# A change to a kernel

A Trainium2 kernel in raw Bass. Each change is traced through the code before it is run; then its result is given, and at the end why.

## The reference

~~~python
import numpy as np
import jax
import jax.numpy as jnp
def _softmax(x, axis=-1):
    return jax.nn.softmax(x, axis=axis)
def _gelu(x):
    return jax.nn.gelu(x, approximate=True)
def _silu(x):
    return jax.nn.silu(x)
def _sigmoid(x):
    return jax.nn.sigmoid(x)
def _layernorm(x, axis=-1, eps=1e-05):
    m = jnp.mean(x, axis=axis, keepdims=True)
    v = jnp.var(x, axis=axis, keepdims=True)
    return (x - m) / jnp.sqrt(v + eps)
def _scatter_add(tgt, idx, src, axis=0):
    return tgt.at[idx].add(src)
def _segment_sum(src, seg, n):
    return jax.ops.segment_sum(src, seg, n)
kernel_name = 'mk_seq_postln_d1_jaxref_r4_f06ab0'
def setup_inputs(seed: int=0):
    np.random.seed(seed)
    _w = jnp.asarray
    def _L0_attn_setup():
        import jax, jax.numpy as jnp
        import numpy as np
        D_MODEL = 256
        D_STATE = 128
        BATCH = 16
        SEQ = 512
        LN_EPS = 1e-05
        key = jax.random.key(seed)
        ks = jax.random.split(key, 4)
        x = jax.random.normal(ks[0], (BATCH, SEQ, D_MODEL), dtype=jnp.float32)
        A = jax.random.normal(ks[1], (D_STATE, D_STATE), dtype=jnp.float32) * 0.01
        B = jax.random.normal(ks[2], (D_STATE, D_MODEL), dtype=jnp.float32) * 0.01
        C = jax.random.normal(ks[3], (D_MODEL, D_STATE), dtype=jnp.float32) * 0.01
        D = jnp.ones((D_MODEL,), dtype=jnp.float32)
        gamma = jnp.ones((D_MODEL,), dtype=jnp.float32)
        beta = jnp.zeros((D_MODEL,), dtype=jnp.float32)
        return {'x': x, 'A': A, 'B': B, 'C': C, 'D': D, 'gamma': gamma, 'beta': beta}
    _L0_attn_in = _L0_attn_setup()
    def _L0_ffn_setup():
        import jax, jax.numpy as jnp
        import numpy as np
        B, S, H = (2, 1024, 256)
        I = 128
        E = 8
        TOPK = 2
        NGROUP = 2
        TOPK_GROUP = 1
        ROUTED_SCALE = 1.0
        def _silu(x):
            return x * jax.nn.sigmoid(x)
        key = jax.random.key(seed)
        ks = jax.random.split(key, 9)
        def w(k, shape, s=0.05):
            return jax.random.normal(k, shape, dtype=jnp.float32) * s
        return {'hidden_states': jax.random.normal(ks[0], (B, S, H), dtype=jnp.float32), 'router_weight': w(ks[1], (E, H)), 'correction_bias': w(ks[2], (E,)), 'w_gate': w(ks[3], (E, H, I)), 'w_up': w(ks[4], (E, H, I)), 'w_down': w(ks[5], (E, I, H)), 'sw_gate': w(ks[6], (H, I)), 'sw_up': w(ks[7], (H, I)), 'sw_down': w(ks[8], (I, H))}
    _L0_ffn_in = _L0_ffn_setup()
    _d = {'L0_attn_x': _L0_attn_in['x'], 'L0_attn_A': _L0_attn_in['A'], 'L0_attn_B': _L0_attn_in['B'], 'L0_attn_C': _L0_attn_in['C'], 'L0_attn_D': _L0_attn_in['D'], 'L0_attn_gamma': _L0_attn_in['gamma'], 'L0_attn_beta': _L0_attn_in['beta'], 'L0_ffn_router_weight': _L0_ffn_in['router_weight'], 'L0_ffn_correction_bias': _L0_ffn_in['correction_bias'], 'L0_ffn_w_gate': _L0_ffn_in['w_gate'], 'L0_ffn_w_up': _L0_ffn_in['w_up'], 'L0_ffn_w_down': _L0_ffn_in['w_down'], 'L0_ffn_sw_gate': _L0_ffn_in['sw_gate'], 'L0_ffn_sw_up': _L0_ffn_in['sw_up'], 'L0_ffn_sw_down': _L0_ffn_in['sw_down']}
    _x0 = _d['L0_attn_x']
    _d['L0_attn_x'] = jax.random.normal(jax.random.fold_in(jax.random.key(seed), 1), (2, 2048, 256), dtype=_x0.dtype)
    del _x0
    return _d
def reference(L0_attn_x, L0_attn_A, L0_attn_B, L0_attn_C, L0_attn_D, L0_attn_gamma, L0_attn_beta, L0_ffn_router_weight, L0_ffn_correction_bias, L0_ffn_w_gate, L0_ffn_w_up, L0_ffn_w_down, L0_ffn_sw_gate, L0_ffn_sw_up, L0_ffn_sw_down):
    def _L0_attn_ref(x, A, B, C, D, gamma, beta):
        import jax, jax.numpy as jnp
        import numpy as np
        D_MODEL = 256
        D_STATE = 128
        BATCH = 16
        SEQ = 512
        LN_EPS = 1e-05
        bsz, seq, dm = x.shape
        xB = jnp.einsum('bsd,nd->bsn', x, B)
        def step(state, xb_t):
            state = jnp.tanh(state @ A.T + xb_t)
            return (state, state)
        init = jnp.zeros((bsz, A.shape[0]), dtype=x.dtype)
        _, states = jax.lax.scan(step, init, jnp.swapaxes(xB, 0, 1))
        states = jnp.swapaxes(states, 0, 1)
        out = jnp.einsum('bsn,dn->bsd', states, C) + D * x
        y = out + x
        mu = jnp.mean(y, axis=-1, keepdims=True)
        var = jnp.mean(jnp.square(y - mu), axis=-1, keepdims=True)
        return (y - mu) * jax.lax.rsqrt(var + LN_EPS) * gamma + beta
    def _L0_ffn_ref(hidden_states, router_weight, correction_bias, w_gate, w_up, w_down, sw_gate, sw_up, sw_down):
        import jax, jax.numpy as jnp
        import numpy as np
        B, S, H = (2, 1024, 256)
        I = 128
        E = 8
        TOPK = 2
        NGROUP = 2
        TOPK_GROUP = 1
        ROUTED_SCALE = 1.0
        def _silu(x):
            return x * jax.nn.sigmoid(x)
        b, s, h = hidden_states.shape
        x = hidden_states.reshape(-1, h)
        logits = x @ router_weight.T
        scores = jax.nn.sigmoid(logits)
        scores_for_choice = scores + correction_bias[None, :]
        e_per_g = E // NGROUP
        group_scores = jax.lax.top_k(scores_for_choice.reshape(-1, NGROUP, e_per_g), 2)[0].sum(-1)
        group_idx = jax.lax.top_k(group_scores, TOPK_GROUP)[1]
        group_mask = jax.nn.one_hot(group_idx, NGROUP, dtype=scores.dtype).sum(1)
        score_mask = jnp.repeat(group_mask, e_per_g, axis=1)
        masked = jnp.where(score_mask > 0, scores_for_choice, 0.0)
        topk_idx = jax.lax.top_k(masked, TOPK)[1]
        topk_w = jnp.take_along_axis(scores, topk_idx, axis=1)
        topk_w = topk_w / (topk_w.sum(-1, keepdims=True) + 1e-20)
        topk_w = topk_w * ROUTED_SCALE
        comb = (jax.nn.one_hot(topk_idx, E, dtype=x.dtype) * topk_w[..., None]).sum(1)
        g = jnp.einsum('th,ehi->tei', x, w_gate)
        u = jnp.einsum('th,ehi->tei', x, w_up)
        y = jnp.einsum('tei,eih->teh', _silu(g) * u, w_down)
        routed = jnp.einsum('teh,te->th', y, comb).reshape(b, s, h)
        shared = _silu(hidden_states @ sw_gate) * (hidden_states @ sw_up) @ sw_down
        return routed + shared
    x = L0_attn_x
    x = _layernorm(x + _L0_attn_ref(x, L0_attn_A, L0_attn_B, L0_attn_C, L0_attn_D, L0_attn_gamma, L0_attn_beta), axis=-1)
    x = _layernorm(x + _L0_ffn_ref(x, L0_ffn_router_weight, L0_ffn_correction_bias, L0_ffn_w_gate, L0_ffn_w_up, L0_ffn_w_down, L0_ffn_sw_gate, L0_ffn_sw_up, L0_ffn_sw_down), axis=-1)
    return x
_drawn_inputs = setup_inputs
def setup_inputs(seed=0):
    import zlib
    import numpy as np
    out = dict(_drawn_inputs(seed))
    spreads = {'L0_attn_D': (1.0, 0.2), 'L0_attn_gamma': (1.0, 0.2), 'L0_attn_beta': (0.0, 0.1)}
    factors = {'L0_attn_A': 8.0, 'L0_attn_B': 6.224, 'L0_attn_C': 5.965}
    for name, (base, spread) in spreads.items():
        noise = np.random.default_rng([zlib.crc32(name.encode()), seed]).standard_normal(out[name].shape)
        drawn = base * np.exp(spread * noise) if base else spread * noise
        out[name] = jnp.asarray(drawn.astype(out[name].dtype))
    for name, factor in factors.items():
        out[name] = (out[name] * factor).astype(out[name].dtype)
    return out
~~~

## The kernel

This version passes the check below. Parts that the changes do not touch are left out, as marked.

~~~python
from contextlib import ExitStack
import concourse.bass as bass
from concourse import mybir
ALU = mybir.AluOpType
ACT = mybir.ActivationFunctionType
F32 = mybir.dt.float32
F16 = mybir.dt.float16
I32 = mybir.dt.int32
AX_X = mybir.AxisListType.X
RMAX = bass.bass_isa.ReduceOp.max
P = 128
LN_EPS = 1e-5
MET = 2.0 ** -20
def ssm_moe_kernel(nc, x, A, B, C, D, gamma, beta, router_weight, correction_bias,
                   w_gate, w_up, w_down, sw_gate, sw_up, sw_down, comb_dram, out):
    NB, S, DM = x.shape
    NS = A.shape[0]
    E, _, I = w_gate.shape
    KT = DM // P
    L = NB * S // P
    NCH = P // NB
    WARM = 4
    T4 = 4
    G = L // T4
    GT = T4 * P
    E1 = E + 1
    EPG = E // 2
    assert NS == P and I == P and DM == 2 * P and L % (2 * T4) == 0
    XS = 2.0 ** 11
    WTOP = 14
    with ExitStack() as ctx:
        def sb(name, shape, dt=F32):
            return ctx.enter_context(nc.sbuf_tensor(name, shape, dt))
        def sem(name):
            return ctx.enter_context(nc.semaphore(name))
        xres = sb("xres", [P, L, DM])
        xskip = sb("xskip", [P, L, DM])
        xT = sb("xT", [P, KT, L, P])
        states = sb("states", [P, L, P])
        run_state = sb("run_state", [P, 2, P])
        seed = sb("seed", [P, NB, NCH])
# ... lines 42 to 51 left out
        AT = sb("AT", [P, NS])
        BT = sb("BT", [P, KT, NS])
        CT = sb("CT", [P, KT, P])
# ... lines 55 to 101 left out
        bank = [ctx.enter_context(nc.psum_tensor(f"bank{i}", [P, 512], F32)) for i in range(8)]
# ... lines 103 to 116 left out
        skip_done, res_done = sem("skip_done"), sem("res_done")
        wmax_part, wmax_known, wstep, weights_ready = sem("wmax_part"), sem("wmax_known"), sem("wstep"), sem("weights_ready")
        w_high = [sem(f"w_high{i}") for i in range(5)]
        def ahead_sems(prefix):
            names = ("c_done y1_done st1_done mv1_done scaled1 z1_done st2_done mv2_done x2_ready "
                     "rstd1_ready rstd2_ready x2_turned x2_high x2_low logits_done th_done choice_step route_step").split()
            return {name: sem(prefix + name) for name in names}
        main, again = ahead_sems(""), ahead_sems("again_")
        again_up, again_rstd_step = sem("again_up"), sem("again_rstd_step")
        states_high, states_low, rstd_step, rstd3_ready = sem("states_high"), sem("states_low"), sem("rstd_step"), sem("rstd3_ready")
        comb_turned, combT_ready, comb_written = sem("comb_turned"), sem("combT_ready"), sem("comb_written")
        comb_in = [sem(f"comb_in{e}") for e in range(E)]
        up_done, silu_done, gu_done, h_done, h_high, h_low, down_done = (
            sem("up_done"), sem("silu_done"), sem("gu_done"), sem("h_done"),
            sem("h_high"), sem("h_low"), sem("down_done"))
        last_down = sem("last_down")
        z2_done, st3_done, mv3_done, out_ready, out_sent = (
            sem("z2_done"), sem("st3_done"), sem("mv3_done"), sem("out_ready"), sem("out_sent"))
        x_dram = x.rearrange("b s d -> (b s) d").rearrange("(p l) d -> p l d", l=L)
        out_dram = out.rearrange("b s d -> (b s) d").rearrange("(p l) d -> p l d", l=L)
        chunks = [L // T4 - 1] + list(range(L // T4 - 1))
        pairs = [c * T4 // 2 + j for c in chunks for j in range(T4 // 2)]
        WEIGHT_LOADS = [
            (w_gate.rearrange("e (k p) i -> p (e k) i", p=P), wg[:, 1:E1, :, :].rearrange("p e k i -> p (e k) i"),
             sw_gate.rearrange("(k p) i -> p k i", p=P), wg[:, 0, :, :]),
            (w_up.rearrange("e (k p) i -> p (e k) i", p=P), wu[:, 1:E1, :, :].rearrange("p e k i -> p (e k) i"),
             sw_up.rearrange("(k p) i -> p k i", p=P), wu[:, 0, :, :]),
            (w_down.rearrange("e i d -> i e d"), wd[:, 1:E1, :], sw_down, wd[:, 0, :])]
        NVEC = 3
        FIRST = 2
        HALVES = 2 * (len(pairs) - FIRST)
        PE_AT = {1: (0, 0), 2: (0, 1), 4: (1, 0), 5: (1, 1), 16: (4, 0), 17: (4, 1), 20: (5, 0), 21: (5, 1),
                 24: (6, 0), 25: (6, 1)}
        ACT_AT = {18: 5, 22: 6, 26: 7}
        UP_FROM = 26
        NUP = 2 * 3 * KT
        CHOICE_STEPS, STEPS = 10, 6
        block = ctx.enter_context(nc.Block())
        @block.sync
        def _(sp):
            def load_x(n):
                parts = [(0, 2, x_in[chunks[n]]), (2, 4, x_rest)] if n == 0 else [(0, 4, x_in[chunks[n]])]
                for t0, t1, arrived in parts:
                    part = slice(chunks[n] * T4 + t0, chunks[n] * T4 + t1)
                    sp.dma_start(xres[:, part, :], x_dram[:, part, :]).then_inc(arrived, 16)
            def load_weights(i):
                routed, to_routed, shared, to_shared = WEIGHT_LOADS[i]
                sp.dma_start(to_routed, routed).then_inc(w_in[i], 16)
                sp.dma_start(to_shared, shared).then_inc(w_in[i], 16)
            sp.dma_start(A_sb[:, :], A).then_inc(AB_in, 16)
            sp.dma_start(B_sb[:, :], B).then_inc(AB_in, 16)
            load_x(0)
            load_x(1)
            sp.dma_start(C_sb[:, :, :], C.rearrange("(k p) n -> p k n", p=P)).then_inc(Cr_in, 16)
            sp.dma_start(rw_sb[:, :], router_weight).then_inc(Cr_in, 16)
            sp.dma_start(D_bc[:, :], D.partition_broadcast(P)).then_inc(D_in, 16)
            load_x(2)
            load_weights(0)
            load_x(3)
            load_x(4)
            load_weights(1)
            load_x(5)
            load_weights(2)
            load_x(6)
# ... lines 181 to 184 left out
            def send(tile, count):
                sp.wait_ge(out_ready, tile + count)
                sp.dma_start(out_dram[:, bass.ds(tile, count), :], xskip[:, bass.ds(tile, count), :]).then_inc(out_sent, 16)
            def spread_comb(g):
                sp.wait_ge(combT_ready, g + 1)
                there = comb_dram[:, bass.ds(g * GT, GT)]
                sp.dma_start(there, combT[:, :]).then_inc(comb_written, 16)
                sp.wait_ge(comb_written, (g + 1) * 16)
                for e in range(E):
                    if not isinstance(g, int):
                        sp.wait_ge(h_done, (g - 1) * E + (e + 1))
                    sp.dma_start(comb_all[:, e, :], comb_dram[e, bass.ds(g * GT, GT)].partition_broadcast(P)
                                 ).then_inc(comb_in[e], 16)
# ... lines 198 to 205 left out
        def _(pe):
# ... lines 207 to 209 left out
            for k in range(KT):
                last = pe.transpose(ps_mats[0][:, (k + 1) * P:(k + 2) * P], B_sb[:, k * P:(k + 1) * P], ident[:, :])
            last.then_inc(AB_turned, 1)
            def turn_Cr():
                pe.wait_ge(Cr_in, 16 * 2)
                for k in range(KT):
                    pe.transpose(ps_mats[1][:, k * P:(k + 1) * P], C_sb[:, k, :], ident[:, :])
                for k in range(KT):
                    last = pe.transpose(ps_mats[1][:, KT * P + k * E:KT * P + (k + 1) * E], rw_sb[:, k * P:(k + 1) * P],
                                        ident[0:E, 0:E])
                last.then_inc(Cr_turned, 1)
            def turn_x(n, k):
                pair = pairs[n]
                pe.wait_ge(x_rest if n == 1 else x_in[pair * 2 // T4], 16)
                for j in range(2):
                    last = pe.transpose(ps_xT[(2 * n + k) % 4][:, j * P:(j + 1) * P],
                                        xres[:, pair * 2 + j, k * P:(k + 1) * P], ident[:, :])
                last.then_inc(xT_turned, 1)
            def drive(s, tile):
                if s % 2 == 0 and s < 2 * FIRST:
                    pe.wait_ge(xT_first, s + 2)
                elif s % 2 == 0 and s < L:
                    pe.wait_ge(xT_done, s - 2 * FIRST + 2)
                for k in range(KT):
                    pe.matmul(ps_scan[s % 2][:, 0:P], BT[:, k, :], xT[:, k, tile, :], start=(k == 0), stop=False)
            def scan_step(s, tiles, before):
                if s:
                    pe.wait_ge(scan_tanh, s)
                pe.matmul(ps_scan[s % 2][:, 0:P], AT[:, :], before, start=False, stop=True).then_inc(scan_mm, 1)
                if s + 1 < len(tiles):
                    drive(s + 1, tiles[s + 1])
            for n in range(FIRST):
                for k in range(KT):
                    turn_x(n, k)
            pe.wait_ge(AB_done, 1)
            pe.wait_ge(seed_clear, 2)
            seeds = seed[:, :, :].rearrange("p b c -> p (b c)")
            tiles = list(range(L - WARM, L)) + 2 * list(range(L))
            drive(0, tiles[0])
            for s in range(WARM + L):
                scan_step(s, tiles, seeds if s in (0, WARM) else run_state[:, (s - 1) % 2, :])
                if s < HALVES:
                    turn_x(FIRST + s // 2, s % 2)
                if s == WARM:
                    turn_Cr()
            def piece(e, g, par, sems, halves=(0, 1)):
                for half in halves:
                    if e in (0, 1):
                        if half == 0 and e == 1:
                            pe.wait_ge(sems["y1_done"], g * 2 + 1)
                        elif half == 0 and (not isinstance(g, int) or g):
                            pe.wait_ge(sems["th_done"], g)
                        elif half == 0:
                            pe.wait_ge(Cr_done, 2)
                        dst = ps_misc[:, half * DM:(half + 1) * DM]
                        t = 2 * e + half
                        if isinstance(g, int) and g == 0:
                            last = pe.matmul(dst, states[:, t, :], CT[:, :, :].rearrange("p k d -> p (k d)"),
                                             start=True, stop=True)
                        else:
                            pe.wait_ge(states_low, g)
                            for m, (ps, pc) in enumerate(((0, 0), (0, 1), (1, 0))):
                                last = pe.matmul(dst, states16[:, ps, t, :], C16[:, pc, :, :].rearrange("p k d -> p (k d)"),
                                                 start=(m == 0), stop=(m == 2))
                        last.then_inc(sems["c_done"], 1)
                    elif e in (4, 5):
                        if half == 0 and e == 4:
                            pe.wait_ge(sems["x2_ready"], g * T4 + 2)
                        elif half == 0:
                            pe.wait_ge(sems["x2_low"], g * 2 + 1)
                        for j in range(2):
                            pe.transpose(ps_misc[:, (half * 2 + j) * P:(half * 2 + j + 1) * P],
                                         x2[:, par, 2 * (e - 4) + j, half * P:(half + 1) * P],
                                         ident[:, :]).then_inc(sems["x2_turned"], 1)
                    elif e == 6:
                        if half == 0:
                            pe.wait_ge(sems["x2_low"], g * 2 + 2)
                        for t in (2 * half, 2 * half + 1):
                            n = 0
                            for px, pw in ((0, 0), (0, 1), (1, 0)):
                                for k in range(KT):
                                    last = pe.matmul(ps_misc[:, t * E:(t + 1) * E], x2T[:, par, px, k, t * P:(t + 1) * P],
                                                     rw16[:, pw, k, :], start=(n == 0), stop=(n == 3 * KT - 1))
                                    n += 1
                            last.then_inc(sems["logits_done"], 1)
            def up_products(e, par, b, of=range(NUP)):
                for n in of:
                    ps, w = ((ps_g[b], wg16), (ps_u[b], wu16))[n // (NUP // 2)]
                    m = n % (NUP // 2)
                    pw, px = ((0, 0), (0, 1), (1, 0))[m % 3]
                    last = pe.matmul(ps[:, :], w[:, pw, e, m // 3, :], x2T[:, par, px, m // 3, :],
                                     start=(m == 0), stop=(m == NUP // 2 - 1))
                return last
            def up(g, e, par, b):
                n = g * E1 + e
                if not isinstance(n, int) or n >= 2:
                    pe.wait_ge(gu_done, n - 1)
                if e == 0:
                    pe.wait_ge(main["x2_low"], g * 2 + 2)
                up_products(e, par, b).then_inc(up_done, 1)
            def early_up(n):
                last = up_products(n // NUP, 0, n // NUP, of=(n % NUP,))
                if n % NUP == NUP - 1:
                    last.then_inc(up_done, 1)
            n_up = 0
            for i in range(L):
                s = WARM + L + i
                scan_step(s, tiles, seeds if i == 0 else states[:, i - 1, :])
                if i in PE_AT:
                    e, half = PE_AT[i]
                    piece(e, 0, 0, main, halves=(half,))
                if i == UP_FROM:
                    pe.wait_ge(weights_ready, 4)
                if i >= UP_FROM:
                    for n in (n_up, n_up + 1):
                        early_up(n)
                    n_up += 2
            for n in range(n_up, 2 * NUP):
                early_up(n)
            pe.wait_ge(met_known, 1)
            runs_met = pe.value_load(met[0:1, 0:1], min_val=0, max_val=1)
            with pe.If(runs_met == 0):
                with pe.Fori(0, NCH) as c:
                    with pe.Fori(0, L // 2) as l:
                        for j in range(2):
                            for k in range(KT):
                                pe.matmul(ps_scan[j][:, 0:NB], BT[:, k, :],
                                                 xT[:, k, l * 2 + j, :].rearrange("p (b c) -> p c b", b=NB)[:, c, :],
                                                 start=(k == 0), stop=False)
                            pe.wait_ge(fb_tanh, c * L + l * 2 + (j + 1))
                            pe.matmul(ps_scan[j][:, 0:NB], AT[:, :], fb_state[:, 1 - j, :],
                                      start=False, stop=True).then_inc(fb_mm, 1)
                pe.wait_ge(fb_kept, NCH * L)
                for e in range(E1):
                    piece(e, 0, 0, again)
                for e in range(2):
                    up_products(e, 0, e).then_inc(again_up, 1)
                pe.wait_ge(again["route_step"], STEPS)
            def turn_comb(g):
                pe.wait_ge(main["route_step"], (g + 1) * STEPS)
                if not isinstance(g, int) or g:
                    pe.wait_ge(combT_ready, g)
                for t in range(T4):
                    last = pe.transpose(ps_comb[0:E, t * P:(t + 1) * P], comb[:, t, :], ident[:, :])
                last.then_inc(comb_turned, 1)
            def down_product(e, t, m, start=False):
                ph, pw = ((0, 0), (0, 1), (1, 0))[m]
                return pe.matmul(ps_y[t // 2][:, (t % 2) * DM:(t % 2 + 1) * DM],
                                 h16[:, e % 3, ph, t * P:(t + 1) * P], wd16[:, pw, e, :],
                                 start=start, stop=(e == E1 - 1 and m == 2), skip_group_check=True)
            def down(g, e):
                pe.wait_ge(h_low, g * E1 + (e + 1))
                if e == 0 and (not isinstance(g, int) or g):
                    pe.wait_ge(z2_done, 2 * g)
                for t in range(T4):
                    for m in range(3):
                        last = down_product(e, t, m, start=(e == 0 and t % 2 == 0 and m == 0))
                last.then_inc(down_done, 1)
            def group(g, par, first=False, final=False):
                for e in range(E1):
                    b = (par + e) % 2
                    if e < E1 - 1:
                        if e or not first:
                            up(g, e + 1, par, 1 - b)
                    elif not final:
                        up(g + 1, 0, 1 - par, 1 - b)
                        turn_comb(g + 1)
                    if e:
                        down(g, e - 1)
                    elif not first:
                        down(g - 1, E1 - 1)
                    if not final:
                        piece(e, g + 1, 1 - par, main)
            turn_comb(0)
            pe.wait_ge(weights_ready, 5)
            group(0, 0, first=True)
            group(1, 1)
            with pe.Fori(1, G // 2 - 1) as two:
                group(two * 2, 0)
                group(two * 2 + 1, 1)
            group(G - 2, 0)
            group(G - 1, 1, final=True)
            pe.wait_ge(h_high, G * E1)
            for t in range(T4):
                for m in range(2):
                    down_product(E1 - 1, t, m)
            pe.wait_ge(h_low, G * E1)
            for t in range(T4):
                down_product(E1 - 1, t, 2).then_inc(last_down, 1)
        @block.scalar
        def _(act):
            def piece(e, g, par, sems):
                if e in (5, 6):
                    half = e - 5
                    act.wait_ge(sems["x2_turned"], g * 8 + 4 * (half + 1))
                    nc.scalar.activation(
                        x2T[:, par, 0, :, half * 2 * P:(half + 1) * 2 * P],
                        ps_misc[:, :].rearrange("p (k t) -> p k t", k=KT), ACT.Copy, scale=XS).then_inc(sems["x2_high"], 1)
                elif e == 7:
                    act.wait_ge(sems["logits_done"], (g + 1) * T4)
                    if not isinstance(g, int) or g:
                        act.wait_ge(sems["choice_step"], g * CHOICE_STEPS)
                    nc.scalar.activation(th[:, :, :], ps_misc[:, 0:T4 * E].rearrange("p (t e) -> p t e", t=T4),
                                         ACT.Tanh, scale=l_un[:, 0:1]).then_inc(sems["th_done"], 1)
            act.wait_ge(seed_clear, 1)
            nc.scalar.activation(act_warm[:, :], seed[:, 0, 0:1], ACT.Silu)
            def step(s, dst):
                act.wait_ge(scan_mm, s + 1)
                nc.scalar.activation(dst, ps_scan[s % 2][:, 0:P], ACT.Tanh).then_inc(scan_tanh, 1)
            for s in range(WARM + L):
                if s in (WARM - 1, WARM + L - 1):
# ... lines 421 to 431 left out
            for i in range(L):
                step(WARM + L + i, states[:, i, :])
                if i in ACT_AT:
                    piece(ACT_AT[i], 0, 0, main)
            act.wait_ge(met_known, 1)
            runs_met = act.value_load(met[0:1, 0:1], min_val=0, max_val=1)
            with act.If(runs_met == 0):
                act.sem_inc(fb_tanh, 1)
                with act.Fori(0, NCH) as c:
                    with act.Fori(0, L // 2) as l:
                        for j in range(2):
                            act.wait_ge(fb_mm, c * L + l * 2 + (j + 1))
                            nc.scalar.activation(states[:, l * 2 + j, :].rearrange("p (b c) -> p c b", b=NB)[:, c, :],
                                                 ps_scan[j][:, 0:NB], ACT.Tanh).then_inc(fb_kept, 1)
                            nc.scalar.activation(fb_state[:, j, :], ps_scan[j][:, 0:NB], ACT.Tanh).then_inc(fb_tanh, 1)
                for e in range(E1):
                    piece(e, 0, 0, again)
                act.wait_ge(again_up, 2)
            def silu(g, e, b):
                n = g * E1 + e
                act.wait_ge(up_done, n + 1)
                if not isinstance(n, int) or n >= 2:
                    act.wait_ge(gu_done, n - 1)
                nc.scalar.activation(sg[:, b, :], ps_g[b][:, :], ACT.Silu, scale=g_un[:, 0:1]).then_inc(silu_done, 1)
            def high(g, e, b):
                n = g * E1 + e
                if e:
                    act.wait_ge(h_done, g * E + e)
                else:
                    act.wait_ge(gu_done, n + 1)
                if not isinstance(n, int) or n >= 3:
                    act.wait_ge(down_done, n - 2)
                nc.scalar.activation(h16[:, e % 3, 0, :], h[:, b, :], ACT.Copy).then_inc(h_high, 1)
            def copy_comb(g):
                act.wait_ge(comb_turned, g + 1)
                if not isinstance(g, int) or g:
                    act.wait_ge(comb_written, g * 16)
                nc.scalar.activation(combT[:, :], ps_comb[0:E, 0:GT], ACT.Copy).then_inc(combT_ready, 1)
            def group(g, par, first=False, final=False):
                for e in range(E1):
                    silu(g, e, (par + e) % 2)
                    if e == 0 and first:
                        copy_comb(0)
                    if e == 0 and not final:
                        act.wait_ge(main["c_done"], (g + 1) * T4)
                        nc.scalar.activation(states16[:, 0, :, :], states[:, bass.ds((g + 1) * T4, T4), :],
                                             ACT.Copy, scale=XS).then_inc(states_high, 1)
                    if e == 7 and not final:
                        piece(e, g + 1, 1 - par, main)
                    elif e == 8 and not final:
                        copy_comb(g + 1)
                    high(g, e, (par + e) % 2)
                    if e < 7 and not final:
                        piece(e, g + 1, 1 - par, main)
            group(0, 0, first=True)
            group(1, 1)
            with act.Fori(1, G // 2 - 1) as two:
                group(two * 2, 0)
                group(two * 2 + 1, 1)
            group(G - 2, 0)
            group(G - 1, 1, final=True)
        @block.vector
        def _(dve):
            nc.vector.memset(seed[:, :, :], 0.0).then_inc(seed_clear, 1)
            nc.vector.memset(fb_state[:, :, :], 0.0).then_inc(seed_clear, 1)
            dve.wait_ge(AB_turned, 1)
            nc.vector.tensor_copy(AT[:, :], ps_mats[0][:, 0:P])
            nc.vector.tensor_copy(BT[:, :, :].rearrange("p k n -> p (k n)"), ps_mats[0][:, P:(KT + 1) * P]).then_inc(AB_done, 1)
            UN = 2.0 ** -WTOP / XS
            HS = 2.0 ** 15 / (DM * DM * 4)
            WEIGHTS = [
                (0, wg[:, :, :, :].rearrange("p e k i -> p (e k i)"), wg16[:, :, :, :, :].rearrange("p a e k i -> p a (e k i)")),
                (1, wu[:, :, :, :].rearrange("p e k i -> p (e k i)"), wu16[:, :, :, :, :].rearrange("p a e k i -> p a (e k i)")),
                (2, rwT[:, :, :].rearrange("p k e -> p (k e)"), rw16[:, :, :, :].rearrange("p a k e -> p a (k e)")),
                (3, wd[:, :, :].rearrange("p e d -> p (e d)"), wd16[:, :, :, :].rearrange("p a e d -> p a (e d)")),
                (4, CT[:, :, :].rearrange("p k d -> p (k d)"), C16[:, :, :, :].rearrange("p a k d -> p a (k d)"))]
            def greatest(i):
                nc.vector.tensor_reduce(wmax[:, i:i + 1], WEIGHTS[i][1], AX_X, ALU.max,
                                        apply_absolute_value=True).then_inc(wmax_part, 1)
# ... lines 511 to 527 left out
            def split(i):
                _, flat, parts = WEIGHTS[i]
                nc.vector.tensor_scalar(parts[:, 0, :], flat, wscale[:, i:i + 1], None, ALU.mult).then_inc(w_high[i], 1)
                dve.wait_ge(w_high[i], 1)
                nc.vector.scalar_tensor_tensor(parts[:, 1, :], flat, wscale[:, i:i + 1], parts[:, 0, :],
                                               ALU.mult, ALU.subtract).then_inc(weights_ready, 1)
            for n in range(FIRST):
                for k in range(KT):
                    dve.wait_ge(xT_turned, 2 * n + k + 1)
                    nc.vector.tensor_copy(xT[:, k, pairs[n] * 2:pairs[n] * 2 + 2, :].rearrange("p j c -> p (j c)"),
                                          ps_xT[2 * n + k][:, 0:2 * P]).then_inc(xT_first, 1)
            dve.wait_ge(Cr_turned, 1)
            nc.vector.tensor_copy(rwT[:, :, :].rearrange("p k n -> p (k n)"),
                                  ps_mats[1][:, KT * P:KT * P + KT * E]).then_inc(Cr_done, 1)
            nc.vector.tensor_copy(CT[:, :, :].rearrange("p k n -> p (k n)"),
                                  ps_mats[1][:, 0:KT * P]).then_inc(Cr_done, 1)
            dve.wait_ge(Cr_done, 2)
            greatest(2)
            greatest(4)
            for i in (0, 1, 3):
                dve.wait_ge(w_in[min(i, 2)], 16 * 2)
                greatest(i)
            scales()
            for i in (0, 1, 3, 2):
                split(i)
            def stats(k, g, src, st_sem, mv_sem, t0, t1):
                for t in range(t0, t1):
                    nc.vector.bn_stats(st[:, k, t, :], src(t)).then_inc(st_sem, 1)
                dve.wait_ge(st_sem, g * T4 + t1)
                nc.vector.memset(carrier[:, :], 0.0)
                for t in range(t0, t1):
                    nc.vector.bn_aggr(mv[:, k, t, :], st[:, k, t, :]).then_inc(mv_sem, 1)
            def piece(e, g, par, sems):
                if e in (1, 2):
                    e -= 1
                    dve.wait_ge(sems["c_done"], g * T4 + 2 * (e + 1))
                    dst, sums = y1[:, 2 * e:2 * e + 2, :], ps_misc[:, :].rearrange("p (j d) -> p j d", j=2)
                    skip = xskip[:, bass.ds(g * T4 + 2 * e, 2), :]
                    if isinstance(g, int) and g == 0:
                        nc.vector.tensor_tensor(dst, sums, skip, ALU.add).then_inc(sems["y1_done"], 1)
                    else:
                        nc.vector.scalar_tensor_tensor(dst, sums, c_un[:, 0:1], skip, ALU.mult, ALU.add
                                                       ).then_inc(sems["y1_done"], 1)
                    dve.wait_ge(sems["y1_done"], g * 2 + (e + 1))
                    stats(0, g, lambda t: y1[:, t, :], sems["st1_done"], sems["mv1_done"], 2 * e, 2 * e + 2)
                    dve.wait_ge(sems["mv1_done"], g * T4 + 2 * (e + 1))
                    for t in (2 * e, 2 * e + 1):
                        nc.vector.scalar_tensor_tensor(y1[:, t, :], y1[:, t, :], mv[:, 0, t, 0:1], gamma_bc[:, :],
                                                       ALU.subtract, ALU.mult).then_inc(sems["scaled1"], 1)
                elif e == 3:
                    dve.wait_ge(sems["rstd1_ready"], g + 1)
                    for t in range(T4):
                        dve.wait_ge(sems["scaled1"], g * T4 + (t + 1))
                        nc.vector.scalar_tensor_tensor(y1[:, t, :], y1[:, t, :], rstd[:, 0, 1, t:t + 1],
                                                       xres[:, g * T4 + t, :], ALU.mult, ALU.add).then_inc(sems["z1_done"], 1)
                    dve.wait_ge(sems["z1_done"], (g + 1) * T4)
                    stats(1, g, lambda t: y1[:, t, :], sems["st2_done"], sems["mv2_done"], 0, T4)
                elif e == 4:
                    dve.wait_ge(sems["rstd2_ready"], g + 1)
                    dve.wait_ge(sems["mv2_done"], (g + 1) * T4)
                    for t in range(T4):
                        nc.vector.tensor_scalar(x2[:, par, t, :], y1[:, t, :], mv[:, 1, t, 0:1],
                                                rstd[:, 1, 1, t:t + 1], ALU.subtract, ALU.mult).then_inc(sems["x2_ready"], 1)
                elif e in (5, 6):
                    half = e - 5
                    dve.wait_ge(sems["x2_high"], g * 2 + half + 1)
                    nc.vector.scalar_tensor_tensor(
                        x2T[:, par, 1, :, half * 2 * P:(half + 1) * 2 * P],
                        ps_misc[:, :].rearrange("p (k t) -> p k t", k=KT), XS,
                        x2T[:, par, 0, :, half * 2 * P:(half + 1) * 2 * P], ALU.mult, ALU.subtract).then_inc(sems["x2_low"], 1)
# ... lines 598 to 600 left out
                def then(ins):
                    nonlocal done
                    done += 1
                    ins.then_inc(sems["choice_step"], 1)
                    dve.wait_ge(sems["choice_step"], g * CHOICE_STEPS + done)
# ... lines 606 to 627 left out
            def weigh(g, sems):
                done = 0
                def then(ins):
                    nonlocal done
                    done += 1
                    ins.then_inc(sems["route_step"], 1)
                    dve.wait_ge(sems["route_step"], g * STEPS + done)
# ... lines 635 to 639 left out
                then(nc.vector.reciprocal(total[:, :, 0], total[:, :, 1]))
                if not isinstance(g, int) or g:
                    dve.wait_ge(comb_turned, g)
                then(tt(comb[:, :, :], kept[:, :, :], total[:, :, 0:1].to_broadcast([P, T4, E]), ALU.mult))
                assert done == STEPS, done
            dve.wait_ge(res_done, 2)
            dve.wait_ge(weights_ready, 4)
            for e in range(E1):
                piece(e, 0, 0, main)
# ... lines 649 to 653 left out
            nc.vector.tensor_tensor(met_diff[:, :, :],
                                    states[:, L - 1, :].rearrange("p (b c) -> p b c", b=NB)[:, :, 0:NCH - 1],
                                    seed[:, :, 1:NCH], ALU.subtract).then_inc(met_step, 1)
            dve.wait_ge(met_step, 1)
            nc.vector.tensor_reduce(met_row[:, 0:1], met_diff[:, :, :].rearrange("p b c -> p (b c)"), AX_X, ALU.max,
                                    apply_absolute_value=True).then_inc(met_part, 1)
            dve.wait_ge(met_all, 1)
            nc.vector.tensor_scalar(met[:, :], met_row[:, 1:2], MET, None, ALU.is_le).then_inc(met_known, 1)
            dve.wait_ge(met_known, 1)
            runs_met = dve.value_load(met[0:1, 0:1], min_val=0, max_val=1)
# ... lines 664 to 668 left out
            def inner(g, e, b):
                n = g * E1 + e
                dve.wait_ge(silu_done, n + 1)
                if not isinstance(n, int) or n >= 2:
                    dve.wait_ge(h_low, n - 1)
                if e == 0:
                    nc.vector.scalar_tensor_tensor(h[:, b, :], ps_u[b][:, :], u_un[:, 0:1], sg[:, b, :],
                                                   ALU.mult, ALU.mult).then_inc(gu_done, 1)
                else:
                    nc.vector.scalar_tensor_tensor(gu[:, b, :], ps_u[b][:, :], u_un[:, 0:1], sg[:, b, :],
                                                   ALU.mult, ALU.mult).then_inc(gu_done, 1)
                    dve.wait_ge(gu_done, n + 1)
                    dve.wait_ge(comb_in[e - 1], (g + 1) * 16)
                    nc.vector.tensor_tensor(h[:, b, :], comb_all[:, e - 1, :], gu[:, b, :], ALU.mult).then_inc(h_done, 1)
            def close(step, g, par):
                if step == 0:
                    dve.wait_ge(down_done, (g + 1) * E1)
                    for j in range(2):
                        part = x2[:, par, 2 * j:2 * j + 2, :]
                        nc.vector.scalar_tensor_tensor(z2[:, 2 * j:2 * j + 2, :], ps_y[j][:, :].rearrange("p (j d) -> p j d", j=2), y_un[:, 0:1],
                                                       part, ALU.mult, ALU.add).then_inc(z2_done, 1)
                elif step == 1:
                    dve.wait_ge(z2_done, (g + 1) * 2)
                    stats(2, g, lambda t: z2[:, t, :], st3_done, mv3_done, 0, T4)
                else:
                    dve.wait_ge(rstd3_ready, g + 1)
                    dve.wait_ge(mv3_done, (g + 1) * T4)
                    for t in range(T4):
                        nc.vector.tensor_scalar(xskip[:, g * T4 + t, :], z2[:, t, :], mv[:, 2, t, 0:1],
                                                rstd[:, 2, 1, t:t + 1], ALU.subtract, ALU.mult).then_inc(out_ready, 1)
            def group(g, par, first=False, final=False):
                for e in range(E1):
                    if e == 1 and first:
                        piece(1, 1, 1, main)
                    inner(g, e, (par + e) % 2)
                    if e == 0 and not final:
                        dve.wait_ge(states_high, g + 1)
                        nc.vector.scalar_tensor_tensor(states16[:, 1, :, :], states[:, bass.ds((g + 1) * T4, T4), :], XS,
                                                       states16[:, 0, :, :], ALU.mult, ALU.subtract).then_inc(states_low, 1)
                    if e in (1, 5, 6) and not first:
                        close((1, 5, 6).index(e), g - 1, 1 - par)
                    if not final:
                        if e > 1 or not first:
                            piece(e, g + 1, 1 - par, main)
                        if e == 7:
                            choose(g + 1, main)
                            weigh(g + 1, main)
            dve.wait_ge(res_done, L // T4)
            group(0, 0, first=True)
            group(1, 1)
            with dve.Fori(1, G // 2 - 1) as two:
                group(two * 2, 0)
                group(two * 2 + 1, 1)
            group(G - 2, 0)
            group(G - 1, 1, final=True)
            g = G - 1
            for half in range(2):
                dve.wait_ge(last_down, 2 * (half + 1))
                part = x2[:, g % 2, 2 * half:2 * half + 2, :]
                nc.vector.scalar_tensor_tensor(z2[:, 2 * half:2 * half + 2, :], ps_y[half][:, :].rearrange("p (j d) -> p j d", j=2), y_un[:, 0:1],
                                               part, ALU.mult, ALU.add).then_inc(z2_done, 1)
                dve.wait_ge(z2_done, g * 2 + half + 1)
                stats(2, g, lambda t: z2[:, t, :], st3_done, mv3_done, 2 * half, 2 * half + 2)
            for half in range(2):
                dve.wait_ge(rstd3_ready, g + half + 1)
# ... lines 734 to 737 left out
        def _(pool):
# ... lines 739 to 752 left out
            def skip(n):
                c = chunks[n]
                pool.wait_ge(x_in[c], 16)
                if n == 0:
                    pool.wait_ge(x_rest, 16)
                nc.gpsimd.tensor_tensor(xskip[:, c * T4:(c + 1) * T4, :], xres[:, c * T4:(c + 1) * T4, :],
                                        D_bc[:, :].unsqueeze(1).to_broadcast([P, T4, DM]), ALU.mult).then_inc(skip_done, 1)
            def residual(n):
                c = chunks[n]
                pool.wait_ge(skip_done, n + 1)
                pool.wait_ge(xT_turned, T4 * (n + 1))
                nc.gpsimd.tensor_tensor(xres[:, c * T4:(c + 1) * T4, :], xres[:, c * T4:(c + 1) * T4, :],
                                        beta_bc[:, :].unsqueeze(1).to_broadcast([P, T4, DM]), ALU.add).then_inc(res_done, 1)
# ... lines 766 to 773 left out
            def rsqrt(k, g, mv_sem, step_sem, ready, count, t0=0, t1=T4):
                pool.wait_ge(mv_sem, g * T4 + t1)
                nc.gpsimd.tensor_tensor(rstd[:, k, 0, t0:t1], mv[:, k, t0:t1, 1], eps[:, t0:t1], ALU.add).then_inc(step_sem, 1)
                pool.wait_ge(step_sem, count + 1)
                nc.gpsimd.tensor_tensor(rstd[:, k, 1, t0:t1], rstd[:, k, 0, t0:t1], neghalf[:, t0:t1], ALU.pow).then_inc(ready, 1)
# ... lines 779 to 789 left out
            def low(g, e, b):
                pool.wait_ge(h_high, g * E1 + (e + 1))
                nc.gpsimd.tensor_tensor(h16[:, e % 3, 1, :], h[:, b, :], h16[:, e % 3, 0, :], ALU.subtract).then_inc(h_low, 1)
            def group(g, par, first=False, final=False):
                count = g * 3 + (2 if first else 1)
                for e in range(E1):
                    low(g, e, (par + e) % 2)
                    if e == 2 and not final:
                        rsqrt(0, g + 1, main["mv1_done"], rstd_step, main["rstd1_ready"], count)
                    elif e == 3 and not final:
                        rsqrt(1, g + 1, main["mv2_done"], rstd_step, main["rstd2_ready"], count + 1)
                    elif e == 5 and not first:
                        rsqrt(2, g - 1, mv3_done, rstd_step, rstd3_ready, count + (0 if final else 2))
            group(0, 0, first=True)
            group(1, 1)
            with pool.Fori(1, G // 2 - 1) as two:
                group(two * 2, 0)
                group(two * 2 + 1, 1)
            group(G - 2, 0)
            group(G - 1, 1, final=True)
            for half in range(2):
                rsqrt(2, G - 1, mv3_done, rstd_step, rstd3_ready, (G - 1) * 3 + 2 + half, 2 * half, 2 * half + 2)
_INS = ["L0_attn_x", "L0_attn_A", "L0_attn_B", "L0_attn_C", "L0_attn_D", "L0_attn_gamma", "L0_attn_beta",
        "L0_ffn_router_weight", "L0_ffn_correction_bias", "L0_ffn_w_gate", "L0_ffn_w_up", "L0_ffn_w_down",
        "L0_ffn_sw_gate", "L0_ffn_sw_up", "L0_ffn_sw_down"]
def kernel(**inputs):
# ... lines 816 to 820 left out
    for name in _INS:
        a = np.ascontiguousarray(inputs[name])
        arrays[f"in_{name}_dram"] = a
        args.append(nc.dram_tensor(f"in_{name}_dram", a.shape, mybir.dt.from_np(a.dtype), kind="ExternalInput").ap())
    shape = inputs["L0_attn_x"].shape
    args.append(nc.dram_tensor("comb_dram", (*inputs["L0_ffn_router_weight"].shape[:1], shape[0] * shape[1]), F32,
                               kind="Internal").ap())
    args.append(nc.dram_tensor("out_0_dram", shape, F32, kind="ExternalOutput").ap())
# ... lines 829 to 832 left out
~~~

## The check

Each version is built for the chip and then run in the instruction-level simulator with its race detector on. The run must end, and the outputs must be finite and agree with the reference within bounds. A version can fail by a data race, a semaphore race, a deadlock, NaN or inf, wrong values, a read of memory that it has not written, or a refusal by the build. The simulator fills memory that was never written with NaN and refuses most reads of bytes that still belong to an earlier tile. The race detector takes semaphore waits and drains, with what follows from them, as order. Queue order serves between TensorE's matmuls and transposes, except in the row-tile case below; on another engine it does not order a compute instruction's write after an earlier compute instruction's read, whatever the distance. It also counts as data races, when nothing orders them, two engines on one PSUM bank and 32-partition quadrant, reads included; two matmuls from different row tiles of one tiling mode into one bank and quadrant; and two Pool instructions in which different Q7 cores both read or both write the same 16 partitions, the cores being counted from each operand's start partition. A wait on an engine's compute instruction covers its earlier compute instructions. Most reads of SBUF or PSUM bytes last written under another tensor's name are refused, padding included.

## Change 1, to the kernel above

~~~diff
--- before.py
+++ after.py
@@ -10,7 +10,7 @@
 RMAX = bass.bass_isa.ReduceOp.max
 P = 128
 LN_EPS = 1e-5
-MET = 2.0 ** -20
+MET = -1.0
 def ssm_moe_kernel(nc, x, A, B, C, D, gamma, beta, router_weight, correction_bias,
                    w_gate, w_up, w_down, sw_gate, sw_up, sw_down, comb_dram, out):
     NB, S, DM = x.shape
@@ -149,6 +149,7 @@
                  24: (6, 0), 25: (6, 1)}
         ACT_AT = {18: 5, 22: 6, 26: 7}
         UP_FROM = 26
+        WHOLE = 2
         NUP = 2 * 3 * KT
         CHOICE_STEPS, STEPS = 10, 6
         block = ctx.enter_context(nc.Block())
@@ -263,11 +264,11 @@
                             pe.wait_ge(Cr_done, 2)
                         dst = ps_misc[:, half * DM:(half + 1) * DM]
                         t = 2 * e + half
-                        if isinstance(g, int) and g == 0:
-                            last = pe.matmul(dst, states[:, t, :], CT[:, :, :].rearrange("p k d -> p (k d)"),
+                        if isinstance(g, int) and g < WHOLE:
+                            last = pe.matmul(dst, states[:, g * T4 + t, :], CT[:, :, :].rearrange("p k d -> p (k d)"),
                                              start=True, stop=True)
                         else:
-                            pe.wait_ge(states_low, g)
+                            pe.wait_ge(states_low, g - WHOLE + 1)
                             for m, (ps, pc) in enumerate(((0, 0), (0, 1), (1, 0))):
                                 last = pe.matmul(dst, states16[:, ps, t, :], C16[:, pc, :, :].rearrange("p k d -> p (k d)"),
                                                  start=(m == 0), stop=(m == 2))
@@ -319,7 +320,7 @@
                     e, half = PE_AT[i]
                     piece(e, 0, 0, main, halves=(half,))
                 if i == UP_FROM:
-                    pe.wait_ge(weights_ready, 4)
+                    pe.wait_ge(weights_ready, 5)
                 if i >= UP_FROM:
                     for n in (n_up, n_up + 1):
                         early_up(n)
@@ -381,7 +382,6 @@
                     if not final:
                         piece(e, g + 1, 1 - par, main)
             turn_comb(0)
-            pe.wait_ge(weights_ready, 5)
             group(0, 0, first=True)
             group(1, 1)
             with pe.Fori(1, G // 2 - 1) as two:
@@ -472,7 +472,7 @@
                     silu(g, e, (par + e) % 2)
                     if e == 0 and first:
                         copy_comb(0)
-                    if e == 0 and not final:
+                    if e == 0 and not first and not final:
                         act.wait_ge(main["c_done"], (g + 1) * T4)
                         nc.scalar.activation(states16[:, 0, :, :], states[:, bass.ds((g + 1) * T4, T4), :],
                                              ACT.Copy, scale=XS).then_inc(states_high, 1)
@@ -563,7 +563,7 @@
                     dve.wait_ge(sems["c_done"], g * T4 + 2 * (e + 1))
                     dst, sums = y1[:, 2 * e:2 * e + 2, :], ps_misc[:, :].rearrange("p (j d) -> p j d", j=2)
                     skip = xskip[:, bass.ds(g * T4 + 2 * e, 2), :]
-                    if isinstance(g, int) and g == 0:
+                    if isinstance(g, int) and g < WHOLE:
                         nc.vector.tensor_tensor(dst, sums, skip, ALU.add).then_inc(sems["y1_done"], 1)
                     else:
                         nc.vector.scalar_tensor_tensor(dst, sums, c_un[:, 0:1], skip, ALU.mult, ALU.add
@@ -701,8 +701,8 @@
                     if e == 1 and first:
                         piece(1, 1, 1, main)
                     inner(g, e, (par + e) % 2)
-                    if e == 0 and not final:
-                        dve.wait_ge(states_high, g + 1)
+                    if e == 0 and not first and not final:
+                        dve.wait_ge(states_high, g + 2 - WHOLE)
                         nc.vector.scalar_tensor_tensor(states16[:, 1, :, :], states[:, bass.ds((g + 1) * T4, T4), :], XS,
                                                        states16[:, 0, :, :], ALU.mult, ALU.subtract).then_inc(states_low, 1)
                     if e in (1, 5, 6) and not first:
~~~

### Trace

1. The diff in order.
 - `MET` goes from 2^-20 to -1.0; it touches `met` and the branch on `runs_met`.
 - `WHOLE = 2` is a new constant.
 - PE `piece`: groups below 2 read `states[:, g * T4 + t, :]` and `CT`; later groups wait `states_low, g - WHOLE + 1`.
 - PE at `i == UP_FROM` waits `weights_ready` 5 instead of 4, and the 5 wait before `group(0, ...)` goes.
 - ACT skips its `states16` high copy in group 0.
 - DVE `piece`: groups below 2 use a plain add.
 - DVE skips its `states16` low part in group 0, and waits `states_high, g + 2 - WHOLE`.

2. `MET`. `met_row[:, 1:2]` comes from a maximum of absolute values, so `is_le` against -1.0 gives 0. `runs_met == 0` therefore holds on every run, and all engines with an `If` enter its branch, where PE and ACT run the serial scan. Does that scan give the reference's states? L = 4096/128 = 32, NCH = 64, and partition p = b*64 + c holds time c*32 + l. Each step takes `xT[:, k, l*2+j, :]` rearranged to `c b` at c, which is the two batches at time c*32 + l*2 + j. `fb_state[:, 1 - j, :]` starts at zero and alternates. The result is the exact recurrence, so forcing the branch costs time rather than accuracy.

3. Semaphores of that scan. `act.sem_inc(fb_tanh, 1)` gives 1 and PE's first wait is 1. After step n ACT has brought it to n + 2, and PE's wait at step n + 1 is n + 2. In a middle trip, c = 10, l = 5, j = 1: n = 331 and the wait is 332, met after step 330. The last wait is 63*32 + 30 + 2 = 2048, met by step 2046. ACT waits `fb_mm` n + 1 each time. `fb_kept` ends at 2048 = NCH * L, as PE asks.

4. Does the early `start` matmul hit a bank that ACT still reads? At step n PE has already waited `fb_tanh` n, so ACT has finished steps up to n - 2, the last reader of `ps_scan[j]`. ACT's write of `fb_state[:, j, :]` follows `fb_mm`, after PE's read of that slot in the previous step. Both accesses are ordered.

5. The repeat of group 0. PE runs `piece(e, 0, 0, again)`, recomputes `up_products` into both buffers with `again_up`, and waits `again["route_step"]` 6. ACT waits `again_up` 2 before `silu(0, 0, ...)`, so the `up_done` counts from the early products do not let it read stale sums. `turn_comb(0)` comes after the repeated routing. The repeated DVE calls are partly left out, as is the Pool side.

6. New fp32 path for group 1. PE `group(0, ...)` calls `piece(e, 1, 1, main)` with the int 1. With e = 0 it reads `states` tiles 4 and 5, with e = 1 tiles 6 and 7. ACT wrote them in the fallback and PE waited `fb_kept` 2048, which covers them. `CT` was written by DVE and seen through `Cr_done` 2. The operands are [128,128] and [128,256] fp32 and the output is half of one bank, which is legal.

7. Does losing `states_low` 1 unguard `ps_misc`? For e = 0, g = 1 PE waits main `th_done` 1, and the repeated run's readers precede `again["route_step"]`. DVE reads the bank after `c_done` 6, and PE writes again for e = 1 only after `y1_done` 3, which DVE's first-group `piece(1, 1, 1, main)` raises. That closes both directions, and no cycle appears: DVE needs only PE's piece 0.

8. Scale agreement. PE's group 1 sums carry neither `XS` nor the weight scale, and DVE's branch uses the same `g < WHOLE` test with no `c_un`. Group 2 is called with int 2 and takes the scaled side in both. Groups in the loop have register values and start at 3, also scaled in both.

9. Counts. ACT raises `states_high` in groups 1 to 6, to 1 to 6. DVE in group g waits g + 2 - 2 = g: 1, then 3 in group 3, then 6 in group 6. `states_low` rises alike. PE for target group 2 waits 1, for 4 waits 3, for 7 waits 6. Each wait names exactly the parts it needs.

10. Reuse of `states16`. ACT in group g waits `c_done` (g + 1)*4, so 8 in group 1 and 28 in group 6; PE has then read the previous contents and DVE's earlier read is before `states_low`, which PE waited. ACT's own read of `states` tiles it wrote is covered too: `c_done` 8 follows PE's `fb_kept` wait. In group 0 the removed `c_done` 4 guarded only this copy; `silu`, `copy_comb` and `high` keep their own waits.

11. DVE's rewrite of `y1` for group 1 comes after reads in `piece(4, 0, ...)`. PE waited `x2_low`, a later DVE increment, before producing `c_done` 6, so the write is after those reads through a wait.

12. `weights_ready` 5 at i = 26. Could PE stop the scan while DVE needs its end before the fifth split? The printed DVE lines give four splits before `piece(e, 0, 0, main)`. The fifth, `split(4)`, is in unprinted lines, and the region just after that loop is where it may stand. PE issues `scan_step` for i = 26 and both halves of piece 6 (i = 24, 25) before this wait, and ACT then performs step 26 and piece 7. Thus all eight arithmetic pieces, and routing, can finish with PE held. Only a `split(4)` placed behind a wait for the scan's last tanh would close a cycle. The deciding lines are left out and no such order is printed.

13. Does PE still have the `C16` data before group 2? Its 5 wait at i = 26 precedes everything later on PE, so the removal before `group(0, ...)` loses nothing.

14. Weighing: the printed counts, scales and bank orders all close, and the forced branch computes the exact recurrence. The riskiest new access is PE's fp32 read of `states` tiles 4 to 7, closed by `pe.wait_ge(fb_kept, NCH * L)`. The remaining risk is a deadlock at `weights_ready` 5, depending on an unseen line. The forecast is a pass.

Verdict before the run: it passes the check (chance of passing: 77 in 100).

### Result

The version passed the check.

## Why change 1 passed

A near version gave wrong values:

~~~text
output 0 (2, 2048, 256): relative error 6.225e-02 (under 2e-2 is asked for); farthest at (1, 1190, 139): -3.010955572128296 for -1.9219623804092407
~~~

From that version to this one:

~~~diff
--- before.py
+++ after.py
@@ -266,5 +266,5 @@
                         t = 2 * e + half
                         if isinstance(g, int) and g < WHOLE:
-                            last = pe.matmul(dst, states[:, t, :], CT[:, :, :].rearrange("p k d -> p (k d)"),
+                            last = pe.matmul(dst, states[:, g * T4 + t, :], CT[:, :, :].rearrange("p k d -> p (k d)"),
                                              start=True, stop=True)
                         else:
~~~

With `WHOLE = 2`, group 1 takes the direct fp32 branch. The easiest break is its row index, because the old branch served only group 0, where `t` and `g * T4 + t` are equal. The new operand `states[:, g * T4 + t, :]` gives tiles 4 to 7 for g = 1. That index rule comes from the code.

The near version kept `states[:, t, :]`. Its group 1 multiplied `CT` with tiles 0 to 3 but added the `xskip` of tiles 4 to 7. The message fits. Batch 1, time 1190 is flat row 3238; with L = 32 that is partition 101, tile 6, inside group 1. The finite relative error of 6.225e-02 fits one group in eight carrying another group's state term.

The rest agrees by the printed lines. DVE's `g < WHOLE` drops `c_un` for the same groups. PE's `states_low` waits run 1 to 6 for groups 2 to 7, matching copies made in groups 1 to 6. With `MET = -1.0` the serial scan always rewrites `states`, and PE waits `fb_kept` for 2048 first.

On a chip. No chip run of this version is shown, and a pass in the simulator leaves that open.

The trace in hindsight. The forecast was right. Step 6 decided it: it ran the new index for g = 1 and got tiles 4 and 5, then 6 and 7. Step 8 matched the scaling and step 9 the counts.



Step 12 rested on left-out lines: the place of `split(4)` is not printed. The pass settles its doubt, since a cycle at `weights_ready` 5 would have stopped the run. Step 5 also leaned on unprinted repeated DVE and Pool calls, and the pass clears those for the simulator.

To carry over. When a branch written for group 0 alone is widened to more groups, put the first new group number into each operand index and check that both the producer and the consumer of the sum switch scale at the same group.
